# A change to a kernel

A Trainium2 kernel in raw Bass. Each change is traced through the code before it is run; then its result is given, and at the end why.

## The inputs

From the reference program:

~~~python
kernel_name = 'mk_gnn_preln_d2_gnn_r64_388e84'
~~~

The reference program's inputs, by name, type and shape:

~~~text
x: float32 [50000, 256]
src: int32 [12500]
dst: int32 [12500]
edge_attr_64: float32 [12500, 64]
edge_weight: float32 [12500]
L0_gnn_ln_g: float32 [256]
L0_gnn_ln_b: float32 [256]
L0_gnn_Wq: float32 [256, 256]
L0_gnn_bq: float32 [256]
L0_gnn_Wk: float32 [256, 256]
L0_gnn_bk: float32 [256]
L0_gnn_Wv: float32 [256, 256]
L0_gnn_bv: float32 [256]
L0_gnn_Wo: float32 [256, 256]
L0_gnn_bo: float32 [256]
L0_gnn_Wdk: float32 [256, 64]
L0_gnn_bdk: float32 [256]
L0_gnn_Wdv: float32 [256, 64]
L0_gnn_bdv: float32 [256]
L1_gnn_W: float32 [256, 256]
L1_gnn_b: float32 [256]
L1_gnn_W1: float32 [256, 256]
L1_gnn_b1: float32 [256]
L1_gnn_W2: float32 [256, 256]
L1_gnn_b2: float32 [256]
~~~

## The kernel

This version passes the check below. Parts that the changes do not touch are left out, as marked.

~~~python
from contextlib import ExitStack
import concourse.bass as bass
from concourse import mybir
P = 128
D = 256
R = 64
N = 50000
E = 12500
KC = D // P
EC = -(-E // P)
ET = E - (EC - 1) * P
G = 4
GN = G * P
# ... lines 14 to 29 stand in the diff
F32 = mybir.dt.float32
BF16 = mybir.dt.bfloat16
F16 = mybir.dt.float16
I32 = mybir.dt.int32
ALU = mybir.AluOpType
ACT = mybir.ActivationFunctionType
class Step:
    def __init__(self, off, reg=None, unroll=1):
        self.off, self.reg, self.unroll = off, reg, unroll
    def back(self, n):
        return Step(self.off - n, self.reg, self.unroll)
    def within(self, count):
        return self.reg is not None or 0 <= self.off < count
    def past(self, n):
        return self.reg is not None or self.off >= n
    def value(self, add=0, times=1):
        if self.reg is None:
            return (self.off + add) * times
        return self.reg * (self.unroll * times) + (self.off + add) * times
    def slot(self, ring):
        return self.off % ring
    def pair(self):
        return self.off // 2 % 2
    def turns(self, ring, times=16, add=1):
        if self.reg is None:
            return times * (self.off // ring + add)
        return self.reg * (times * (self.unroll // ring)) + times * (self.off // ring + add)
def run_steps(eng, count, depth, unroll, warm, body):
    first = -(-(depth + warm) // unroll)
    last = (count - 1) // unroll
    for s in range(first * unroll):
        body(Step(s))
    with eng.Fori(first, last) as reg:
        for u in range(unroll):
            body(Step(u, reg, unroll))
    for s in range(last * unroll, count + depth):
        body(Step(s))
def build(nc, x, src, dst, edge_attr, edge_weight, ln_g, ln_b, Wq, bq, Wk, bk, Wv, bv, Wo, bo,
          Wdk, bdk, Wdv, bdv, W, b, W1, b1, W2, b2, out):
    ctx = ExitStack()
    with ctx:
        def sb(name, shape, dt=F32):
            return ctx.enter_context(nc.sbuf_tensor(name, shape, dt))
        def ring(name, n, shape, dt=F32):
            return [sb(f"{name}{i}", shape, dt) for i in range(n)]
        def sem(name):
# ... lines 76 to 89 stand in the diff
        minus_half = sb("minus_half", [P, 2 * G])
        half_pi = sb("half_pi", [P, 1])
# ... lines 92 to 94 left out
        def place(taken, shape, dt=F32):
# ... lines 96 to 99 left out
            at0 = taken[0]
# ... lines 101 to 110 left out
        def temp(shape, dt=F32):
            return place(early, shape, dt)
# ... lines 113 to 131 left out
        e_rows = temp([EC, 3, P])
        e_rowf = temp([EC, 2, P])
# ... lines 134 to 141 stand in the diff
        ckey = temp([P, EC, 2])
        valid = sb("valid", [P, EC])
        edge_no = temp([P, EC], I32)
        away = temp([P, EC])
# ... lines 146 to 185 stand in the diff
        mv = ring("mv_", 2, [P, 4, 2])
        ve = ring("ve_", 2, [P, 4, 1])
        rs = ring("rs_", 2, [P, 4, 1])
        nb = ring("nb_", 2, [P, 4, 1])
        zT = ring("zT_", 2, [P, 2 * KC, P])
        aT = ring("aT_", 2, [R + 1, P])
# ... lines 192 to 195 left out
        at = ring("at_", 2, [P, 1])
        sa = ring("sa_", 2, [P, 1])
        aa = ring("aa_", 2, [P, 1])
        EQ = ring("eq_", 2, [P, P])
        MSG = ring("msg_", 2, [P, D])
# ... lines 201 to 216 stand in the diff
            return t[:, 2 * i:2 * i + 2, :].rearrange("p a d -> p (a d)").rearrange("p (a d) -> p a d", a=4)
        C0 = [halved(CG[1], i)[:, 0:2, :] for i in range(2)]
        X1e = [halved(CG[1], i)[:, 2:4, :] for i in range(2)]
        H1e = [halved(CG[2], i)[:, 0:2, :] for i in range(2)]
# ... lines 221 to 237 stand in the diff
        X1 = [part(G * D) for _ in range(8)]
        H = [part(G * D) for _ in range(2)]
        H1 = [part(G * D) for _ in range(2)]
# ... lines 241 to 254 stand in the diff
                eng.wait_ge(s, v)
            if not all(isinstance(v, int) for _, v in waits):
                eng.sem_inc(s_pass)
        block = ctx.enter_context(nc.Block())
        @block.sync
        def _(sp):
            sp.wait_ge(s_zero, 1)
            full = (EC - 1) * P
            for i, t in enumerate((src, dst, edge_weight)):
                to = e_rows[:, i, :] if t.dtype == F32 else e_rows[:, i, :].bitcast(I32)
# ... lines 265 to 272 left out
            with nc.allow_non_contiguous_dma(reason="256 numbers, one a partition"):
                for t, v in ((g_col, ln_g), (b_col, ln_b), (b0_col, b), (b1_col, b1)):
                    sp.dma_start(t[:, :], v.rearrange("(c p) -> p c", p=P)).then_inc(s_ldw, 16)
            for i, v in enumerate((bq, bk, bv, b2)):
                sp.dma_start(rows3[:, i * D:(i + 1) * D],
                             v.rearrange("(a d) -> a d", a=1).broadcast_to([3, D])).then_inc(s_ldw, 16)
# ... lines 279 to 294 stand in the diff
                    n = k.off if k.reg is None else None
                    rows = ET if n == EC - 1 else P
                    if k.past(4):
                        pass_on(sp, (m_T, k.value(-3)))
                    sp.dma_start(attr[k.slot(4)][0:rows, :],
                                 edge_attr[bass.ds(k.value(0, P), rows), :]).then_inc(m_attr[k.slot(4)], 16)
                    if k.past(4):
                        pass_on(sp, (m_eq, k.value(-3)))
# ... lines 303 to 309 stand in the diff
                    rows = E - (EP - 1) * 2 * P if k.reg is None and k.off == EP - 1 else 2 * P
# ... lines 311 to 318 left out
            def nodes(s):
                k = s
                if k.within(NG):
                    parts = GT if k.reg is None and k.off == NG - 1 else P
# ... lines 323 to 336 stand in the diff
        @block.gpsimd
        def _(pool):
            c = [0]
            def link(ins):
                c[0] += 1
                ins.then_inc(s_const, 1)
                pool.wait_ge(s_const, c[0])
            link(pool.memset(ones[:, :], 1.0))
            link(pool.memset(before[:, 0:P], 1.0))
            link(pool.affine_select(out=identity[:, :], in_=ones[:, :], compare_op=ALU.is_equal, fill=0.0,
# ... lines 347 to 361 stand in the diff
                width = var.shape[1]
# ... lines 363 to 371 stand in the diff
            def messages(s):
                k = s
                pair, half = k.pair(), k.slot(2)
# ... lines 375 to 393 left out
                if k.within(EC):
                    w = [(m_UB, k.value(1)), (m_idx, k.turns(2, 1))]
# ... lines 396 to 404 stand in the diff
                k = s
                q = k.slot(2)
# ... lines 407 to 418 stand in the diff
                k = s.back(5)
                if k.within(EP):
# ... lines 421 to 444 stand in the diff
            run_steps(pool, NG, NODE_STEPS, 8, 4, nodes)
        @block.vector
        def _(dve):
            c = [0]
            def link(ins):
                c[0] += 1
# ... lines 451 to 465 stand in the diff
                link(dve.memset(aT[i][R:R + 1, :], 1.0))
# ... lines 467 to 481 left out
            link(dve.tensor_scalar(key_i[:, :, :], node_i[:, :, :], 9, 2, ALU.logical_shift_right,
# ... lines 483 to 492 stand in the diff
            link(dve.tensor_tensor(ew_part[:, :, 2], ew_f[:, :], ew_part[:, :, 0], ALU.subtract))
# ... lines 494 to 505 left out
            def col(t, k, i=None):
                if i is not None:
                    return t[:, bass.ds(k.value(0), 1), i]
                at0 = t[:, bass.ds(k.value(0), 1)]
# ... lines 510 to 550 stand in the diff
            for i in range(2):
                link(dve.tensor_copy(piece[:, :], part3[:, :]))
# ... lines 553 to 562 stand in the diff
                return t[(slice(None), bass.ds(k.value(0), 2), *i)]
            def indices(k):
                dve.tensor_copy(ib[k.pair()][:, :, :], pair_of(look, k, slice(None))).then_inc(m_ib, 1)
            def messages(s):
# ... lines 567 to 609 left out
                if m.within(EC):
# ... lines 611 to 613 left out
                    dve.tensor_tensor_reduce(junk_e[:, :], EQ[q][:, :], lower, 1.0, 0.0, ALU.mult, ALU.add,
                                             cnt[m.pair()][:, q:q + 1]).then_inc(m_cnt, 1)
                    dve.wait_ge(m_aa, m.value(1))
                    dve.scalar_tensor_tensor(MSG[q][:, :], bank[:, 2 + q, D:2 * D], aa[q][:, 0:1], DS[q][:, D:2 * D],
# ... lines 618 to 636 stand in the diff
                if last:
                    dve.wait_ge(m_fst, f.turns(2, 1))
                    if f.past(4):
# ... lines 640 to 648 stand in the diff
            run_steps(dve, EC, MESSAGE_STEPS, 4, 4, messages)
            dve.wait_ge(m_xh, EC)
# ... lines 651 to 658 stand in the diff
                z = v.slot(2)
                if v.within(EP):
                    dve.wait_ge(n_rs, v.value(1))
                    dve.scalar_tensor_tensor(nb[z][:, 0:2, :], mv[z][:, 0:2, 0:1], -1.0,
                                             rs[z][:, 0:2, :], ALU.mult, ALU.mult).then_inc(n_nb, 1)
# ... lines 664 to 673 stand in the diff
                        ins = dve.tensor_scalar(EQ2[q][:, i, :], row_s[q][:, :],
                                                src_f[:, bass.ds(a.value(0, 2) + i, 1)], None, ALU.is_equal)
                    ins.then_inc(n_eq, 1)
                    dve.wait_ge(n_x1, a.value(1))
# ... lines 678 to 733 stand in the diff
                if v.within(NG + 2):
                    r = s.back(3)
                    dve.wait_ge(g_rs, v.value(1))
# ... lines 737 to 747 left out
                if a.within(NG):
                    dve.wait_ge(g_x[a.slot(4)], a.turns(4))
                    for j in range(G):
# ... lines 751 to 759 stand in the diff
                if a.within(NG + 2):
                    ins.then_inc(g_st, 1)
# ... lines 762 to 766 left out
                    dve.tensor_scalar(b_ve[a.slot(2)][:, :, :], b_mv[a.slot(2)][:, :, 1:2], EPS, None,
                                      ALU.add).then_inc(g_ve, 1)
                k = s.back(4)
                if k.within(NG):
# ... lines 771 to 786 stand in the diff
            act.wait_ge(s_cos, 1)
# ... lines 788 to 797 left out
            act.wait_ge(s_pre_pe, 6)
            act.activation(w_t[:, :, :].rearrange("p k d -> p (k d)"), bank[:, 3, :], ACT.Copy)
# ... lines 800 to 814 stand in the diff
                k = s.back(10)
                if k.within(EC):
                    act.wait_ge(m_U, k.value(1))
# ... lines 818 to 878 left out
            def nodes(s):
# ... lines 880 to 907 left out
                if k.within(NG):
# ... lines 909 to 914 left out
                    ins.then_inc(g_rT, 1)
# ... lines 916 to 922 stand in the diff
                t = e_rows[:, 2, :] if i == 2 else e_rowf[:, i, :]
                ins = pe.transpose(bank[:, 0, i * P:i * P + EC], t, identity[0:EC, 0:EC])
            ins.then_inc(s_pre_pe, 1)
# ... lines 926 to 939 left out
                                       identity[:, :])
# ... lines 941 to 962 stand in the diff
                                    b_col[:, k:k + 1].broadcast_to([P, 3]), wq_t[:, i, k, :],
                                    start=(k == 0), stop=(k == KC - 1))
            ins.then_inc(s_pre_pe, 1)
# ... lines 966 to 1081 left out
def kernel(**inputs):
# ... lines 1083 to 1087 left out
    for name in _INS:
        a = np.ascontiguousarray(inputs[name])
        arrays[f"in_{name}_dram"] = a
        args.append(nc.dram_tensor(f"in_{name}_dram", a.shape, mybir.dt.from_np(a.dtype), kind="ExternalInput").ap())
    args.append(nc.dram_tensor("out_0_dram", (N, D), F32, kind="ExternalOutput").ap())
# ... lines 1093 to 1095 left out
~~~

## The check

Each version is built for the chip and then run in the instruction-level simulator with its race detector on. The run must end, and the outputs must be finite and agree with the reference within bounds. A version can fail by a data race, a semaphore race, a deadlock, NaN or inf, wrong values, a read of memory that it has not written, or a refusal by the build. The simulator fills memory that was never written with NaN and refuses most reads of bytes that still belong to an earlier tile.

## Change 1, to the kernel above

~~~diff
--- before.py
+++ after.py
@@ -14,16 +14,14 @@
 NG = -(-N // GN)
 GT = (N - (NG - 1) * GN) // G
 COLS = NG * G
-SLOTS = -(-2 * E // P) * P
-SPARE = 8
-IDLE0 = SLOTS
-DUMP0 = IDLE0 + SPARE * P
+ROWS = NG * GN
+assert ROWS - N >= P
 MESSAGE_STEPS = 11
 PAIR_STEPS = 5
 NODE_STEPS = 9
 EP = EC // 2
-FILL = 4
-ROWS = -(-(DUMP0 + P) // (FILL * P)) * FILL * P
+FILLS_FIRST = 60
+FILLS_STEP = 5
 CUTOFF = 5.0
 EPS = 1e-5
 PI = 3.14159265358979
@@ -76,14 +74,13 @@
             return ctx.enter_context(nc.semaphore(name))
         def sems(name, n):
             return [sem(f"{name}_{i}") for i in range(n)]
-        sums = nc.dram_tensor("sums_dram", (ROWS, 2 * D), F32).ap()
-        halves = sums.rearrange("r (h d) -> (r h) d", h=2)
-        table = nc.dram_tensor("table_dram", (P * COLS, 2), F32).ap()
+        sums0 = nc.dram_tensor("sums0_dram", (ROWS, D), F32).ap()
+        sums1 = nc.dram_tensor("sums1_dram", (ROWS, D), F32).ap()
+        table = nc.dram_tensor("table_dram", (P * COLS, 1), F32).ap()
         bank = ctx.enter_context(nc.psum_tensor("bank", [P, 8, 512], F32))
         identity = sb("identity", [P, P])
         before = sb("before", [P, 2 * P])
         lower = before[:, P:]
-        upper = sb("upper", [P, P])
         ones = sb("ones", [P, P])
         ones3 = sb("ones3", [3, P], BF16)
         leave3 = sb("leave3", [3, 2])
@@ -134,8 +131,8 @@
         src_f = sb("src_f", [P, EC])
         dst_f = sb("dst_f", [P, EC])
         ew_f = sb("ew_f", [P, EC])
-        look = sb("look", [P, EC, 4], I32)
-        node_i, at_i = look[:, :, 0:2], look[:, :, 2:4]
+        look = sb("look", [P, EC, 3], I32)
+        node_i = look[:, :, 0:2]
         key_i = temp([P, EC, 2], I32)
         key_j = temp([P, EC, 2], I32)
         pkey = temp([P, EC, 2])
@@ -146,40 +143,36 @@
         cut = sb("cut", [P, EC])
         ew_part = temp([P, EC, 3])
         ew_low = [temp([P, EC], BF16) for _ in range(3)]
-        ends_d = sb("ends_d", [P, EC, 2])
+        off_d = sb("off_d", [P, EC])
+        off_s = sb("off_s", [P, EC])
+        norm = sb("norm", [P, EC])
         dump_f = sb("dump_f", [P, 1])
-        dump2_f = sb("dump2_f", [P, 1])
         dump_i = sb("dump_i", [P, 1], I32)
         iota_c = temp([P, COLS], F16)
         iota_p = temp([P, P], F16)
         iota_i = temp([P, COLS], I32)
-        touched = temp([P, COLS])
-        running = temp([P, COLS])
-        idle_f = temp([P, COLS])
-        idle_i = temp([P, COLS], I32)
-        slot_i = sb("slot_i", [P, COLS], I32)
-        pair_f = temp([P, COLS, 2])
         deg1 = temp([P, COLS])
         root = temp([P, COLS])
         turn = temp([P, COLS])
+        some = temp([P, COLS])
+        dinv = sb("dinv", [P, COLS])
         dinv2 = sb("dinv2", [P, COLS])
-        base = sb("base", [P, 1])
-        hot_p = [temp([P, 5, P], BF16) for _ in range(2)]
-        hot_c = [temp([P, 2, COLS], BF16) for _ in range(2)]
-        ew_now = [temp([P, 3]) for _ in range(2)]
+        hot_p = [temp([P, 4, P], BF16) for _ in range(4)]
+        hot_c = [temp([P, COLS], BF16) for _ in range(4)]
+        ew_now = [temp([P, 3]) for _ in range(4)]
         s_ld, s_ldw, s_rows = sem("s_ld"), sem("s_ldw"), sem("s_rows")
         s_const, s_dve, s_pre_pe = sem("s_const"), sem("s_dve"), sem("s_pre_pe")
-        s_fill, s_table = sem("s_fill"), sem("s_table")
+        s_fill, s_fill1, s_table = sem("s_fill"), sem("s_fill1"), sem("s_table")
         s_hot, s_hotw, s_hotmm, s_pass = sem("s_hot"), sem("s_hotw"), sem("s_hotmm"), sem("s_pass")
         s_fillrow, s_tab_sb, s_cos, s_zero = sem("s_fillrow"), sem("s_tab_sb"), sem("s_cos"), sem("s_zero")
         s_deg, s_rsq = sem("s_deg"), sem("s_rsq")
-        s_endsf, s_scan, s_turned, s_ready = sem("s_endsf"), sem("s_scan"), sem("s_turned"), sem("s_ready")
+        s_endsf, s_turned, s_ready = sem("s_endsf"), sem("s_turned"), sem("s_ready")
         CG = ring("cg_", 3, [P, G, 2 * D])
-        fill_row = CG[0]
+        fill_b, fill_0 = CG[0][:, 0:2, :], CG[0][:, 2:4, :]
         X2 = [CG[1][:, i, :].rearrange("p (a d) -> p a d", a=2) for i in range(4)]
         H2 = [CG[2][:, i, :].rearrange("p (a d) -> p a d", a=2) for i in range(4)]
         Z2 = ring("z2_", 2, [P, 2, D])
-        ib = ring("ib_", 2, [P, 2, 4], I32)
+        ib = ring("ib_", 2, [P, 2, 3], I32)
         attr = ring("attr_", 4, [P, R])
         row_d = ring("row_d_", 4, [P, P], I32)
         st = ring("st_", 2, [P, 4, 6])
@@ -201,16 +194,15 @@
         ST = ring("stt_", 2, [P, KC, P])
         UB4 = sb("ub4", [P, 4, D])
         UB = [UB4[:, i, :] for i in range(4)]
-        tab_d = ring("tab_d_", 2, [P, 2, 2])
+        tab_d = ring("tab_d_", 2, [P, 2, 1])
         cnt = ring("cnt_", 2, [P, 2])
-        dif = ring("dif_", 2, [P, 2])
         fst = ring("fst_", 2, [P, 2])
         sidx = ring("sidx_", 2, [P, 2], I32)
         m_ib, m_row, m_attr = sem("m_ib"), sems("m_row", 4), sems("m_attr", 4)
         m_x, m_tab = sems("m_x", 4), sems("m_tab", 2)
         (m_st, m_mv, m_ve, m_rs, m_nb, m_h, m_z, m_xh, m_T, m_zT, m_aT, m_D, m_qkv, m_ds, m_kd, m_at, m_sa, m_aa,
-         m_eq, m_cnt, m_dif, m_fst, m_idx, m_msg, m_S, m_ST, m_U, m_UB, m_keep) = [
-            sem("m_" + n) for n in ("st mv ve rs nb h z xh T zT aT D qkv ds kd at sa aa eq cnt dif fst idx msg S ST U "
+         m_eq, m_cnt, m_fst, m_idx, m_msg, m_S, m_ST, m_U, m_UB, m_keep) = [
+            sem("m_" + n) for n in ("st mv ve rs nb h z xh T zT aT D qkv ds kd at sa aa eq cnt fst idx msg S ST U "
                                     "UB keep").split()]
         m_sc = sem("m_sc")
         def halved(t, i):
@@ -221,17 +213,13 @@
         EQ2 = [halved(CG[2], i)[:, 2:4, :] for i in range(2)]
         EN = ring("en_", 2, [P, 2, 2 * P])
         sidx2 = ring("sidx2_", 4, [P, 2], I32)
-        ic = ring("ic_", 2, [P, 2, 2], I32)
+        ic = ring("ic_", 2, [P, 2], I32)
         row_s = ring("row_s_", 2, [P, 2 * P], I32)
-        tab_s = ring("tab_s_", 2, [P, 2, 2])
-        nr = ring("nr_", 2, [P, 2])
-        nr2 = ring("nr2_", 2, [P, 2])
         cnt2 = ring("cnt2_", 2, [P, 2])
-        dif2 = ring("dif2_", 2, [P, 2])
         fst2 = ring("fst2_", 4, [P, 2])
-        n_ic, n_row, n_c0, n_tab, n_sc = sem("n_ic"), sems("n_row", 2), sems("n_c0", 2), sems("n_tab", 2), sem("n_sc")
-        (n_x1, n_st, n_mv, n_ve, n_rs, n_nb, n_h, n_eq, n_cnt, n_nr, n_nr2, n_en, n_fst, n_dif, n_idx, n_U, n_UB) = [
-            sem("n_" + n) for n in "x1 st mv ve rs nb h eq cnt nr nr2 en fst dif idx U UB".split()]
+        n_ic, n_row, n_c0, n_sc = sem("n_ic"), sems("n_row", 2), sems("n_c0", 2), sem("n_sc")
+        (n_x1, n_st, n_mv, n_ve, n_rs, n_nb, n_h, n_eq, n_cnt, n_en, n_fst, n_idx, n_U, n_UB) = [
+            sem("n_" + n) for n in "x1 st mv ve rs nb h eq cnt en fst idx U UB".split()]
         def part(width):
             return place(late, [P, width])
         X = [part(G * D) for _ in range(4)]
@@ -241,14 +229,15 @@
         AG = [part(G * D) for _ in range(2)]
         hT = [part(KC * GN) for _ in range(2)]
         rT = [part(KC * GN) for _ in range(2)]
-        CG = CG + [part(2 * G * D).rearrange("p (j d) -> p j d", j=G)]
-        bi = ring("bi_", 2, [P, 2 * G], I32)
+        rooms = [t[:, 2 * i:2 * i + 2, :].rearrange("p a d -> p (a d)") for t in CG for i in range(2)]
+        S0 = rooms[2:6]
+        S1 = rooms[0:2] + [part(G * D) for _ in range(2)]
         b_st = ring("b_st_", 2, [P, 2 * G, 6])
         b_mv = ring("b_mv_", 2, [P, 2 * G, 2])
         b_ve, b_rs, b_nb = (ring(f"b_{n}_", 2, [P, 2 * G, 1]) for n in ("ve", "rs", "nb"))
-        g_x, g_cg, g_out = sems("g_x", 4), sems("g_cg", 4), sems("g_out", 8)
-        (g_bi, g_st, g_mv, g_ve, g_rs, g_rsd, g_nb, g_h, g_xh, g_x1, g_h1, g_ag, g_T, g_hT, g_m1, g_rT, g_m2, g_fin) = [
-            sem("g_" + n) for n in "bi st mv ve rs rsd nb h xh x1 h1 ag T hT m1 rT m2 fin".split()]
+        g_x, g_s0, g_s1, g_out = sems("g_x", 4), sems("g_s0", 4), sems("g_s1", 4), sems("g_out", 8)
+        (g_st, g_mv, g_ve, g_rs, g_rsd, g_nb, g_h, g_xh, g_x1, g_h1, g_ag, g_T, g_hT, g_m1, g_rT, g_m2, g_fin) = [
+            sem("g_" + n) for n in "st mv ve rs rsd nb h xh x1 h1 ag T hT m1 rT m2 fin".split()]
         s_end2 = sem("s_end2")
         def pass_on(eng, *waits):
             for s, v in waits:
@@ -279,16 +268,18 @@
             for i, v in enumerate((bdk, bdv)):
                 sp.dma_start(wd_t[R:R + 1, i * D:(i + 1) * D], v.rearrange("(a d) -> a d", a=1)).then_inc(s_ldw, 16)
             sp.wait_ge(s_zero, 2)
-            for r in range(FILL):
-                sp.dma_start(fill_row[:, r, 0:D],
+            rows_b = fill_b.rearrange("p a d -> p (a d)")
+            rows_0 = fill_0.rearrange("p a d -> p (a d)")
+            for r in range(G):
+                sp.dma_start(rows_b[:, r * D:(r + 1) * D],
                              bo.rearrange("(a d) -> a d", a=1).broadcast_to([P, D])).then_inc(s_fillrow, 16)
-            sp.wait_ge(s_fillrow, 16 * FILL)
-            to = sums.rearrange("(p k r) d -> p k (r d)", p=P, r=FILL)
-            for k in range(ROWS // (FILL * P)):
-                sp.dma_start(to[:, k, :], fill_row[:, :, :].rearrange("p r d -> p (r d)")).then_inc(s_fill, 16)
+            def group(t, k, parts=P):
+                return t[bass.ds(k.value(0, GN), parts * G), :].rearrange("(p j) d -> p (j d)", j=G)
+            sp.wait_ge(s_fillrow, 16 * G)
+            for i in range(FILLS_FIRST):
+                sp.dma_start(group(sums0, Step(i)), rows_b).then_inc(s_fill, 16)
             sp.wait_ge(s_tab_sb, 1)
-            sp.dma_start(table.rearrange("(p c) k -> p (c k)", p=P),
-                         pair_f[:, :, :].rearrange("p c k -> p (c k)")).then_inc(s_table, 16)
+            sp.dma_start(table.rearrange("(p c) k -> p (c k)", p=P), dinv[:, :]).then_inc(s_table, 16)
             def load_edges(s):
                 k = s
                 if k.within(EC):
@@ -303,7 +294,13 @@
                     sp.dma_start(row_d[k.slot(4)][:, 0:rows],
                                  dst[bass.ds(k.value(0, P), rows)].rearrange("(a e) -> a e", a=1)
                                  .broadcast_to([P, rows])).then_inc(m_row[k.slot(4)], 16)
-            run_steps(sp, EC, 0, 4, 4, load_edges)
+                    sp.dma_start(group(sums1, k), rows_0).then_inc(s_fill1, 16)
+                    if k.reg is None:
+                        at0 = FILLS_FIRST + FILLS_STEP * k.off
+                        for i in range(at0, min(at0 + FILLS_STEP, NG)):
+                            sp.dma_start(group(sums0, Step(i)), rows_b).then_inc(s_fill, 16)
+            assert NG == EC and NG - FILLS_FIRST <= 8 * FILLS_STEP
+            run_steps(sp, EC, 0, 4, 8, load_edges)
             def load_src(s):
                 k = s
                 if k.within(EP):
@@ -323,14 +320,26 @@
                     if k.past(4):
                         pass_on(sp, (g_xh, k.value(-3)))
                     sp.dma_start(X[k.slot(4)][0:parts, :],
-                                 x[bass.ds(k.value(0, GN), parts * G), :].rearrange("(p j) d -> p (j d)", j=G)
-                                 ).then_inc(g_x[k.slot(4)], 16)
+                                 group(x, k, parts)).then_inc(g_x[k.slot(4)], 16)
+                    if not k.past(1):
+                        sp.wait_ge(n_idx, EP)
+                        sp.wait_ge(n_U, EP)
+                    if k.past(4):
+                        pass_on(sp, (g_x1, k.value(-3)))
+                    sp.dma_start(S0[k.slot(4)][0:parts, :], group(sums0, k, parts)).then_inc(g_s0[k.slot(4)], 16)
+                k = s.back(2)
+                if k.within(NG):
+                    parts = GT if k.reg is None and k.off == NG - 1 else P
+                    if not k.past(1):
+                        sp.wait_ge(n_sc, 32 * EP)
+                    if k.past(4):
+                        pass_on(sp, (g_ag, k.value(-3)))
+                    sp.dma_start(S1[k.slot(4)][0:parts, :], group(sums1, k, parts)).then_inc(g_s1[k.slot(4)], 16)
                 k = s.back(STORE)
                 if k.within(NG):
                     parts = GT if k.reg is None and k.off == NG - 1 else P
                     pass_on(sp, (g_fin, k.value(1)))
-                    sp.dma_start(out[bass.ds(k.value(0, GN), parts * G), :].rearrange("(p j) d -> p (j d)", j=G),
-                                 X1[k.slot(8)][0:parts, :]).then_inc(g_out[k.slot(8)], 16)
+                    sp.dma_start(group(out, k, parts), X1[k.slot(8)][0:parts, :]).then_inc(g_out[k.slot(8)], 16)
             run_steps(sp, NG, STORE + 1, 8, 4, nodes)
             for q in range(8):
                 sp.wait_ge(g_out[q], 16 * ((NG - q + 7) // 8))
@@ -347,15 +356,11 @@
                                     base=0, pattern=[[-1, P]], channel_multiplier=1))
             link(pool.affine_select(out=lower, in_=ones[:, :], compare_op=ALU.is_gt, fill=0.0,
                                     base=0, pattern=[[-1, P]], channel_multiplier=1))
-            link(pool.affine_select(out=upper[:, :], in_=ones[:, :], compare_op=ALU.is_gt, fill=0.0,
-                                    base=0, pattern=[[1, P]], channel_multiplier=-1))
             link(pool.iota(edge_no[:, :], [[P, EC]], base=0, channel_multiplier=1))
             link(pool.iota(iota_i[:, :], [[1, COLS]], base=0, channel_multiplier=0))
-            link(pool.iota(idle_i[:, :], [[0, COLS // SPARE], [1, SPARE]], base=IDLE0, channel_multiplier=SPARE))
-            link(pool.iota(dump_i[:, :], [[0, 1]], base=2 * DUMP0, channel_multiplier=2))
+            link(pool.iota(dump_i[:, :], [[0, 1]], base=N, channel_multiplier=1))
             link(pool.memset(minus_half[:, :], -0.5))
             last_node = pool.to_reg(N - 1)
-            last_half = pool.to_reg(2 * ROWS - 1)
             last_row = pool.to_reg(ROWS - 1)
             last_entry = pool.to_reg(P * COLS - 1)
             def inv_sqrt(var, to, ready, done, k):
@@ -363,9 +368,9 @@
                 pool.wait_ge(ready, k.value(1))
                 pool.tensor_tensor(to, var, minus_half[:, 0:width].rearrange("p (a b) -> p a b", b=1),
                                    ALU.pow).then_inc(done, 1)
-            def scatter_add(idx, rows, done):
-                pool.indirect_dma_start(halves, bass.IndirectOffsetOnAxis(idx, 0), rows, None,
-                                        bounds_check=last_half, compute_op=ALU.add).then_inc(done, 16)
+            def scatter_add(sums, idx, rows, done):
+                pool.indirect_dma_start(sums, bass.IndirectOffsetOnAxis(idx, 0), rows, None,
+                                        bounds_check=last_row, compute_op=ALU.add).then_inc(done, 16)
             def gather(to, table, idx, bound, done):
                 pool.indirect_dma_start(to, None, table, bass.IndirectOffsetOnAxis(idx, 0), bounds_check=bound,
                                         oob_is_err=True).then_inc(done, 16)
@@ -396,9 +401,9 @@
                     if k.past(1):
                         w.append((m_sc, k.value(0, 16)))
                     else:
-                        w.append((s_fill, 16 * (ROWS // (FILL * P))))
+                        w.append((s_fill, 16 * NG))
                     pass_on(pool, *w)
-                    scatter_add(sidx[k.pair()][:, k.slot(2):k.slot(2) + 1], UB[k.slot(4)], m_sc)
+                    scatter_add(sums0, sidx[k.pair()][:, k.slot(2):k.slot(2) + 1], UB[k.slot(4)], m_sc)
             run_steps(pool, EC, MESSAGE_STEPS, 4, 4, messages)
             pool.wait_ge(m_sc, 16 * EC)
             def messages2(s):
@@ -407,12 +412,10 @@
                 if k.within(EP):
                     w = [(n_ic, k.value(1))]
                     if k.past(2):
-                        w += [(n_x1, k.value(-1)), (n_nr, k.value(-1)), (n_dif, k.value(-1))]
+                        w.append((n_x1, k.value(-1)))
                     pass_on(pool, *w)
                     for i in range(2):
-                        gather(C0[q][:, i, :], halves, ic[q][:, i, 0:1], last_half, n_c0[q])
-                    for i in range(2):
-                        gather(tab_s[q][:, i, :], table, ic[q][:, i, 1:2], last_entry, n_tab[q])
+                        gather(C0[q][:, i, :], sums0, ic[q][:, i:i + 1], last_row, n_c0[q])
                 k = s.back(1)
                 if k.within(EP):
                     inv_sqrt(ve[k.slot(2)][:, 0:2, :], rs[k.slot(2)][:, 0:2, :], n_ve, n_rs, k)
@@ -421,24 +424,13 @@
                     w = [(n_UB, k.value(1)), (n_idx, k.value(1))]
                     if k.past(1):
                         w.append((n_sc, k.value(0, 32)))
+                    else:
+                        w.append((s_fill1, 16 * NG))
                     pass_on(pool, *w)
                     for i in range(2):
-                        scatter_add(sidx2[k.slot(4)][:, i:i + 1], UB[2 * k.slot(2) + i], n_sc)
+                        scatter_add(sums1, sidx2[k.slot(4)][:, i:i + 1], UB[2 * k.slot(2) + i], n_sc)
             run_steps(pool, EP, PAIR_STEPS, 4, 4, messages2)
-            pool.wait_ge(n_sc, 32 * EP)
             def nodes(s):
-                k = s.back(1)
-                if k.within(NG):
-                    w = []
-                    if k.slot(2) == 0:
-                        w.append((g_bi, k.turns(2, 1)))
-                    if k.past(4):
-                        w.append((g_ag, k.value(-3)))
-                    pass_on(pool, *w)
-                    for j in range(G):
-                        at0 = k.slot(2) * G + j
-                        gather(CG[k.slot(4)][:, j, :], sums, bi[k.pair()][:, at0:at0 + 1], last_row,
-                               g_cg[k.slot(4)])
                 k = s
                 if k.within(NG + 2):
                     inv_sqrt(b_ve[k.slot(2)][:, :, :], b_rs[k.slot(2)][:, :, :], g_ve, g_rs, k)
@@ -451,15 +443,13 @@
                 ins.then_inc(s_dve, 1)
                 dve.wait_ge(s_dve, c[0])
             dve.memset(e_rows[:, :, :], 0.0).then_inc(s_zero, 1)
-            dve.memset(fill_row[:, :, :], 0.0).then_inc(s_zero, 1)
+            dve.memset(fill_0, 0.0).then_inc(s_zero, 1)
             link(dve.memset(half_pi[:, :], PI / 2))
             link(dve.memset(ones3[:, :], 1.0))
-            dve.wait_ge(s_const, 10)
+            dve.wait_ge(s_const, 8)
             link(dve.tensor_copy(iota_c[:, :], iota_i[:, :]))
             link(dve.tensor_copy(iota_p[:, :], iota_i[:, 0:P]))
-            link(dve.tensor_copy(idle_f[:, :], idle_i[:, :]))
             link(dve.tensor_copy(dump_f[:, :], dump_i[:, :]))
-            link(dve.tensor_scalar(dump2_f[:, :], dump_f[:, :], 1.0, None, ALU.add))
             link(dve.tensor_scalar(valid[:, :], edge_no[:, :], float(E), None, ALU.is_lt))
             link(dve.tensor_scalar(leave3[:, :], before[0:3, P:P + 2], -1.0, None, ALU.mult))
             for i in range(2):
@@ -483,10 +473,12 @@
                                    ALU.logical_shift_left))
             link(dve.tensor_scalar(key_j[:, :, :], node_i[:, :, :], G - 1, None, ALU.bitwise_and))
             link(dve.tensor_tensor(ckey[:, :, :], key_i[:, :, :], key_j[:, :, :], ALU.add))
-            link(dve.scalar_tensor_tensor(at_i[:, :, :], pkey[:, :, :], float(COLS), ckey[:, :, :], ALU.mult, ALU.add))
+            link(dve.scalar_tensor_tensor(look[:, :, 2], pkey[:, :, 0], float(COLS), ckey[:, :, 0], ALU.mult, ALU.add))
+            for t, ends in ((off_d, dst_f), (off_s, src_f)):
+                link(dve.tensor_scalar(t[:, :], ends[:, :], dump_f[:, 0:1], None, ALU.subtract))
+                link(dve.tensor_tensor(t[:, :], t[:, :], valid[:, :], ALU.mult))
             link(dve.tensor_scalar(away[:, :], valid[:, :], -1000.0, 1000.0, ALU.mult, ALU.add))
-            for i in range(2):
-                link(dve.tensor_tensor(pkey[:, :, i], pkey[:, :, i], away[:, :], ALU.add))
+            link(dve.tensor_tensor(pkey[:, :, 1], pkey[:, :, 1], away[:, :], ALU.add))
             dve.tensor_copy(ib[0][:, :, :], look[:, 0:2, :]).then_inc(m_ib, 1)
             link(dve.tensor_copy(ew_low[0][:, :], ew_f[:, :]))
             link(dve.tensor_copy(ew_part[:, :, 0], ew_low[0][:, :]))
@@ -510,41 +502,30 @@
                 return at0 if len(t.shape) == 2 else at0.rearrange("p a b -> p (a b)")
             def hot(s):
                 k = s
-                q = k.slot(2)
-                if k.past(2):
-                    dve.wait_ge(s_hotmm, k.value(-1))
-                for i in (1, 0):
-                    dve.tensor_scalar(hot_p[q][:, i, :], iota_p[:, :], col(pkey, k, i), None, ALU.is_equal)
-                    if i == 1:
-                        dve.tensor_copy(ew_now[q][:, :], ew_part[:, bass.ds(k.value(0), 1), :]
-                                        .rearrange("p a b -> p (a b)")).then_inc(s_hot, 1)
-                    ins = dve.tensor_scalar(hot_c[q][:, i, :], iota_c[:, :], col(ckey, k, i), None, ALU.is_equal)
-                ins.then_inc(s_hot, 1)
-            run_steps(dve, EC, 0, 2, 2, hot)
+                q = k.slot(4)
+                if k.past(4):
+                    dve.wait_ge(s_hotmm, k.value(-3))
+                dve.tensor_scalar(hot_p[q][:, 0, :], iota_p[:, :], col(pkey, k, 1), None, ALU.is_equal)
+                dve.tensor_copy(ew_now[q][:, :], ew_part[:, bass.ds(k.value(0), 1), :]
+                                .rearrange("p a b -> p (a b)")).then_inc(s_hot, 1)
+                dve.tensor_scalar(hot_c[q][:, :], iota_c[:, :], col(ckey, k, 1), None, ALU.is_equal)
+                dve.tensor_scalar(hot_p[q][:, 1, :], iota_p[:, :], col(pkey, k, 1), col(ew_part, k, 0),
+                                  ALU.is_equal, ALU.mult).then_inc(s_hot, 1)
+            run_steps(dve, EC, 0, 4, 4, hot)
             dve.wait_ge(s_hotmm, EC)
-            link(dve.tensor_scalar(touched[:, :], bank[:, 1, 0:COLS], 1.0, None, ALU.min))
             link(dve.tensor_scalar(deg1[:, :], bank[:, 2, 0:COLS], 1.0, None, ALU.add))
-            link(dve.tensor_scalar(dinv2[:, :], deg1[:, :], 0.0, None, ALU.is_gt))
+            link(dve.tensor_scalar(some[:, :], deg1[:, :], 0.0, None, ALU.is_gt))
             dve.tensor_scalar(deg1[:, :], deg1[:, :], 1e-30, None, ALU.max).then_inc(s_deg, 1)
-            dve.tensor_tensor_scan(running[:, :], ones[:, 0:1].broadcast_to([P, COLS]), touched[:, :], 0.0,
-                                   ALU.mult, ALU.add).then_inc(s_scan, 1)
-            dve.wait_ge(s_pre_pe, 8)
-            link(dve.tensor_scalar(base[:, :], bank[:, 3, 0:1], -1.0, None, ALU.add))
-            link(dve.scalar_tensor_tensor(running[:, :], running[:, :], base[:, :], idle_f[:, :], ALU.add,
-                                          ALU.subtract))
-            link(dve.tensor_tensor(running[:, :], running[:, :], touched[:, :], ALU.mult))
-            link(dve.tensor_tensor(running[:, :], running[:, :], idle_f[:, :], ALU.add))
-            link(dve.tensor_copy(slot_i[:, :], running[:, :]))
-            link(dve.tensor_scalar(pair_f[:, :, 0], running[:, :], 2.0, None, ALU.mult))
             dve.wait_ge(s_rsq, 1)
             link(dve.reciprocal(root[:, :], root[:, :]))
             link(dve.tensor_tensor(turn[:, :], root[:, :], root[:, :], ALU.mult))
             link(dve.tensor_tensor(turn[:, :], turn[:, :], deg1[:, :], ALU.mult))
             link(dve.tensor_scalar(turn[:, :], turn[:, :], -0.5, 1.5, ALU.mult, ALU.add))
             link(dve.tensor_tensor(root[:, :], root[:, :], turn[:, :], ALU.mult))
-            link(dve.tensor_tensor(pair_f[:, :, 1], root[:, :], dinv2[:, :], ALU.mult))
-            dve.tensor_tensor(dinv2[:, :], pair_f[:, :, 1], pair_f[:, :, 1], ALU.mult).then_inc(s_tab_sb, 1)
-            dve.wait_ge(s_pre_pe, 9)
+            dve.tensor_tensor(dinv[:, :], root[:, :], some[:, :], ALU.mult).then_inc(s_tab_sb, 1)
+            dve.wait_ge(s_tab_sb, 1)
+            link(dve.tensor_tensor(dinv2[:, :], dinv[:, :], dinv[:, :], ALU.mult))
+            dve.wait_ge(s_pre_pe, 8)
             link(dve.tensor_copy(part3[:, D * 3:], rows3[:, D * 3:]))
             link(dve.tensor_tensor(part3[:, 0:2 * D], rows3[:, 0:2 * D], bank[0:3, 4, :], ALU.add))
             link(dve.tensor_tensor(part3[:, 2 * D:3 * D], rows3[:, 2 * D:3 * D], bank[0:3, 5, 0:D], ALU.add))
@@ -553,10 +534,9 @@
                 link(dve.scalar_tensor_tensor(part3[:, :], piece[:, :], leave3[:, i:i + 1], part3[:, :], ALU.mult,
                                               ALU.add))
             link(dve.tensor_copy(bias3[:, :], part3[:, :]))
-            dve.wait_ge(s_pre_pe, 10)
+            dve.wait_ge(s_pre_pe, 9)
             link(dve.tensor_copy(w01[:, :, :].rearrange("p k d -> p (k d)"), bank[:, 6, :]))
             dve.tensor_tensor(b01_col[:, :], b1_col[:, :], bank[:, 7, 0:KC], ALU.add).then_inc(s_ready, 1)
-            dve.wait_ge(s_table, 16)
             for i in range(2):
                 link(dve.memset(mv[i][:, 2:4, :], 0.0))
             def pair_of(t, k, *i):
@@ -618,19 +598,12 @@
                                              ALU.mult, ALU.mult).then_inc(m_msg, 1)
                 last = f.within(EC) and f.slot(2) == 1
                 z, first = f.pair(), f.back(1)
-                if last:
-                    dve.tensor_scalar(dif[z][:, :], pair_of(ends_d, first, 0), dump_f[:, 0:1], None,
-                                      ALU.subtract).then_inc(m_dif, 1)
                 if h.within(EC):
                     dve.tensor_tensor(kept[:, bass.ds(h.value(0), 1), :].rearrange("p a d -> p (a d)"),
                                       X2[h.slot(4)][:, 0, :], H2[h.slot(4)][:, 0, :], ALU.add).then_inc(m_xh, 1)
                 if last:
-                    dve.wait_ge(m_dif, f.turns(2, 1))
-                    dve.scalar_tensor_tensor(fst[z][:, :], cnt[z][:, :], 0.5, dif[z][:, :], ALU.is_lt,
+                    dve.scalar_tensor_tensor(fst[z][:, :], cnt[z][:, :], 0.5, pair_of(off_d, first), ALU.is_lt,
                                              ALU.mult).then_inc(m_fst, 1)
-                    if f.reg is None and f.off == EC - 1:
-                        dve.wait_ge(m_fst, f.turns(2, 1))
-                        link(dve.tensor_tensor(fst[z][:, :], fst[z][:, :], pair_of(valid, first), ALU.mult))
                 if t.within(EC):
                     dve.wait_ge(m_T, t.value(1))
                     dve.tensor_copy(aT[t.slot(2)][0:R, :], bank[0:R, 7, 0:P]).then_inc(m_aT, 1)
@@ -640,9 +613,9 @@
                         dve.wait_ge(m_sc, f.value(-3, 16))
                     dve.tensor_scalar(sidx[z][:, :], fst[z][:, :], dump_f[:, 0:1], None, ALU.add).then_inc(m_idx, 1)
                 if a.within(EC) and a.slot(2) == 1:
-                    pass_on(dve, (m_tab[a.pair()], a.turns(4, 32)))
-                    dve.tensor_copy(pair_of(ends_d, a.back(1), slice(None)), tab_d[a.pair()][:, :, :]
-                                    ).then_inc(m_keep, 1)
+                    dve.wait_ge(m_tab[a.pair()], a.turns(4, 32))
+                    dve.tensor_tensor(pair_of(norm, a.back(1)), tab_d[a.pair()][:, :, 0],
+                                      pair_of(ew_f, a.back(1)), ALU.mult).then_inc(m_keep, 1)
                 n = s.back(-1)
                 if n.within(EC) and n.slot(2) == 0:
                     indices(n)
@@ -651,8 +624,7 @@
             def cols(t, k, *i):
                 return t[(slice(None), bass.ds(k.value(0, 2), 2), *i)]
             def ends(k):
-                dve.tensor_copy(ic[k.slot(2)][:, :, 0], cols(ends_d, k, 0))
-                dve.tensor_copy(ic[k.slot(2)][:, :, 1], cols(look, k, 3)).then_inc(n_ic, 1)
+                dve.tensor_copy(ic[k.slot(2)][:, :], cols(look, k, 0)).then_inc(n_ic, 1)
             ends(Step(0))
             def messages2(s):
                 v = s.back(2)
@@ -664,10 +636,9 @@
                 a = s.back(1)
                 q = a.slot(2)
                 if a.within(EP):
-                    w = [(n_c0[q], a.turns(2, 32))]
+                    dve.wait_ge(n_c0[q], a.turns(2, 32))
                     if a.past(2):
-                        w.append((n_h, a.value(-1)))
-                    pass_on(dve, *w)
+                        dve.wait_ge(n_h, a.value(-1))
                     dve.tensor_tensor(X1e[q], cols(kept, a, slice(None)), C0[q], ALU.add).then_inc(n_x1, 1)
                     dve.wait_ge(n_row[q], a.turns(2))
                     for i in range(2):
@@ -678,56 +649,43 @@
                     for i in range(2):
                         ins = dve.bn_stats(st[q][:, i, :], X1e[q][:, i, :])
                     ins.then_inc(n_st, 1)
-                    dve.wait_ge(n_tab[q], a.turns(2, 32))
-                    dve.tensor_tensor(nr[q][:, :], tab_s[q][:, :, 1], cols(ew_f, a), ALU.mult).then_inc(n_nr, 1)
-                    pass_on(dve, (n_st, a.value(1)))
-                    for i in range(2):
-                        ins = dve.bn_aggr(mv[q][:, i, :], st[q][:, i, :])
-                    ins.then_inc(n_mv, 1)
-                    dve.wait_ge(n_nr, a.value(1))
-                    dve.tensor_tensor(nr2[q][:, :], nr[q][:, :], cols(ends_d, a, 1), ALU.mult).then_inc(n_nr2, 1)
-                    dve.wait_ge(n_mv, a.value(1))
-                    dve.tensor_scalar(ve[q][:, 0:2, :], mv[q][:, 0:2, 1:2], EPS, None, ALU.add).then_inc(n_ve, 1)
                     dve.wait_ge(n_eq, a.value(1))
                     dve.tensor_tensor_reduce(junk_e[:, :], EQ2[q][:, 0, 0:P], lower, 1.0, 0.0, ALU.mult, ALU.add,
                                              cnt2[q][:, 0:1])
+                    pass_on(dve, (n_st, a.value(1)))
+                    for i in range(2):
+                        ins = dve.bn_aggr(mv[q][:, i, :], st[q][:, i, :])
+                    ins.then_inc(n_mv, 1)
                     dve.tensor_tensor_reduce(junk[:, :], EQ2[q][:, 1, :], before[:, :], 1.0, 0.0, ALU.mult,
                                              ALU.add, cnt2[q][:, 1:2]).then_inc(n_cnt, 1)
-                    dve.tensor_scalar(dif2[q][:, :], tab_s[q][:, :, 0], dump_f[:, 0:1], None,
-                                      ALU.subtract).then_inc(n_dif, 1)
-                    dve.wait_ge(n_nr2, a.value(1))
+                    dve.wait_ge(n_mv, a.value(1))
+                    dve.tensor_scalar(ve[q][:, 0:2, :], mv[q][:, 0:2, 1:2], EPS, None, ALU.add).then_inc(n_ve, 1)
                     if a.past(2):
                         dve.wait_ge(n_U, a.value(-1))
                     for i in range(2):
-                        ins = dve.tensor_scalar(EN[q][:, i, :], EQ2[q][:, i, :], nr2[q][:, i:i + 1], None, ALU.mult)
-                        if i == 0:
-                            dve.wait_ge(n_cnt, a.value(1))
-                            dve.wait_ge(n_dif, a.value(1))
-                            dve.scalar_tensor_tensor(fst2[a.slot(4)][:, :], cnt2[q][:, :], 0.5, dif2[q][:, :], ALU.is_lt,
-                                                     ALU.mult).then_inc(n_fst, 1)
+                        ins = dve.tensor_scalar(EN[q][:, i, :], EQ2[q][:, i, :],
+                                                norm[:, bass.ds(a.value(0, 2) + i, 1)], None, ALU.mult)
                     ins.then_inc(n_en, 1)
-                    if a.reg is None and a.off == EP - 1:
-                        dve.wait_ge(n_fst, a.value(1))
-                        link(dve.tensor_tensor(fst2[a.slot(4)][:, :], fst2[a.slot(4)][:, :], cols(valid, a), ALU.mult))
+                    dve.wait_ge(n_cnt, a.value(1))
+                    dve.scalar_tensor_tensor(fst2[a.slot(4)][:, :], cnt2[q][:, :], 0.5, cols(off_s, a), ALU.is_lt,
+                                             ALU.mult).then_inc(n_fst, 1)
                 k = s.back(3)
                 if k.within(EP):
                     dve.wait_ge(n_fst, k.value(1))
                     if k.past(4):
                         dve.wait_ge(n_sc, k.value(-3, 32))
-                    dve.tensor_scalar(sidx2[k.slot(4)][:, :], fst2[k.slot(4)][:, :], dump2_f[:, 0:1], None,
+                    dve.tensor_scalar(sidx2[k.slot(4)][:, :], fst2[k.slot(4)][:, :], dump_f[:, 0:1], None,
                                       ALU.add).then_inc(n_idx, 1)
                 k = s.back(-1)
                 if k.within(EP):
                     if k.past(2):
-                        dve.wait_ge(n_c0[k.slot(2)], k.back(2).turns(2, 32))
+                        pass_on(dve, (n_c0[k.slot(2)], k.back(2).turns(2, 32)))
                     ends(k)
             run_steps(dve, EP, PAIR_STEPS, 4, 4, messages2)
             dve.wait_ge(n_x1, EP)
             dve.sem_inc(s_end2)
             for i in range(2):
                 link(dve.memset(b_mv[i][:, :, :], 0.0))
-            def rows4(t):
-                return t.rearrange("p (j d) -> p j d", j=G)
             def nodes(s):
                 a, v, h = s, s.back(1), s.back(2)
                 z = v.slot(2)
@@ -751,9 +709,8 @@
                         ins = dve.bn_stats(b_st[a.slot(2)][:, j, :], X[a.slot(4)][:, j * D:(j + 1) * D])
                 if h.within(NG):
                     dve.wait_ge(g_xh, h.value(1))
-                    dve.wait_ge(g_cg[h.slot(4)], h.turns(4, 16 * G))
-                    dve.tensor_tensor(rows4(X1[h.slot(8)]), rows4(X1[h.slot(8)]), CG[h.slot(4)][:, :, 0:D],
-                                      ALU.add).then_inc(g_x1, 1)
+                    dve.wait_ge(g_s0[h.slot(4)], h.turns(4))
+                    dve.tensor_tensor(X1[h.slot(8)], X1[h.slot(8)], S0[h.slot(4)], ALU.add).then_inc(g_x1, 1)
                     dve.wait_ge(g_x1, h.value(1))
                     for j in range(G):
                         ins = dve.bn_stats(b_st[a.slot(2)][:, G + j, :], X1[h.slot(8)][:, j * D:(j + 1) * D])
@@ -771,16 +728,19 @@
                     dve.wait_ge(g_h1, k.value(1))
                     if k.past(2):
                         dve.wait_ge(g_T, k.value(-1))
-                    dve.tensor_tensor(rows4(AG[k.slot(2)]), rows4(H1[k.slot(2)]), CG[k.slot(4)][:, :, D:2 * D],
-                                      ALU.add).then_inc(g_ag, 1)
+                    dve.wait_ge(g_s1[k.slot(4)], k.turns(4))
+                    for j in range(G):
+                        at0 = slice(j * D, (j + 1) * D)
+                        ins = dve.scalar_tensor_tensor(AG[k.slot(2)][:, at0], S1[k.slot(4)][:, at0],
+                                                       dinv[:, bass.ds(k.value(0, G) + j, 1)],
+                                                       H1[k.slot(2)][:, at0], ALU.mult, ALU.add)
+                    ins.then_inc(g_ag, 1)
                 k = s.back(8)
                 if k.within(NG):
                     dve.wait_ge(g_m2, k.value(1))
                     to = 4 + 2 * k.slot(2)
                     dve.tensor_tensor(X1[k.slot(8)], X1[k.slot(8)],
                                       bank[:, to:to + 2, :].rearrange("p a b -> p (a b)"), ALU.add).then_inc(g_fin, 1)
-                if a.within(NG) and a.slot(2) == 0:
-                    dve.tensor_copy(bi[a.pair()][:, :], slot_i[:, bass.ds(a.value(0, G), 2 * G)]).then_inc(g_bi, 1)
             run_steps(dve, NG, NODE_STEPS, 8, 4, nodes)
         @block.scalar
         def _(act):
@@ -800,15 +760,15 @@
             act.wait_ge(s_pre_pe, 7)
             act.activation(wd_t[0:R, :], bank[0:R, 0, :], ACT.Copy).then_inc(s_turned, 1)
             def hot(s):
-                q = s.slot(2)
+                q = s.slot(4)
                 act.wait_ge(s_hot, s.value(0, 2) + 1)
-                if s.past(2):
-                    act.wait_ge(s_hotmm, s.value(-1))
-                for i in range(3):
-                    ins = act.activation(hot_p[q][:, 2 + i, :], hot_p[q][:, 1, :], ACT.Copy,
+                if s.past(4):
+                    act.wait_ge(s_hotmm, s.value(-3))
+                for i in (1, 2):
+                    ins = act.activation(hot_p[q][:, 1 + i, :], hot_p[q][:, 0, :], ACT.Copy,
                                          scale=ew_now[q][:, i:i + 1])
                 ins.then_inc(s_hotw, 1)
-            run_steps(act, EC, 0, 2, 2, hot)
+            run_steps(act, EC, 0, 4, 4, hot)
             act.wait_ge(s_deg, 1)
             act.activation(root[:, :], deg1[:, :], ACT.Sqrt).then_inc(s_rsq, 1)
             def messages(s):
@@ -916,7 +876,7 @@
             run_steps(act, NG, NODE_STEPS, 8, 4, nodes)
         @block.tensor
         def _(pe):
-            pe.wait_ge(s_const, 5)
+            pe.wait_ge(s_const, 4)
             pe.wait_ge(s_rows, 96)
             pe.wait_ge(s_endsf, 1)
             for i in range(3):
@@ -941,22 +901,15 @@
             ins.then_inc(s_pre_pe, 1)
             def hot(s):
                 k = s
-                q = k.slot(2)
-                pe.wait_ge(s_hot, k.value(1, 2))
+                q = k.slot(4)
                 first, last = k.reg is None and k.off == 0, k.reg is None and k.off == EC - 1
-                for i in range(2):
-                    pe.matmul(bank[:, 1, 0:COLS], hot_p[q][:, i, :], hot_c[q][:, i, :], start=first and i == 0,
-                              stop=last and i == 1)
-                pe.wait_ge(s_hotw, k.value(1))
                 for i in range(3):
-                    ins = pe.matmul(bank[:, 2, 0:COLS], hot_p[q][:, 2 + i, :], hot_c[q][:, 1, :],
+                    pe.wait_ge(*((s_hot, k.value(1, 2)) if i == 0 else (s_hotw, k.value(1))))
+                    ins = pe.matmul(bank[:, 2, 0:COLS], hot_p[q][:, 1 + i, :], hot_c[q][:, :],
                                     start=first and i == 0, stop=last and i == 2)
                 ins.then_inc(s_hotmm, 1)
-            run_steps(pe, EC, 0, 2, 2, hot)
+            run_steps(pe, EC, 0, 4, 4, hot)
             pe.wait_ge(s_turned, 1)
-            pe.wait_ge(s_scan, 1)
-            pe.matmul(bank[:, 3, 0:1], upper[:, :], running[:, COLS - 1:COLS], start=True,
-                      stop=True).then_inc(s_pre_pe, 1)
             for i in range(3):
                 for k in range(KC):
                     ins = pe.matmul(bank[0:3, 4 + i // 2, (i % 2) * D:(i % 2 + 1) * D],
~~~

### Trace

1. Hunks in order.
- Constants: `ROWS = NG * GN`; `FILLS_FIRST = 60`, `FILLS_STEP = 5`.
- DRAM: `sums`/`halves` become `sums0`, `sums1`; `table` becomes one column wide; `upper` goes.
- SBUF: `look`, `ib` drop to three entries; `off_d`, `off_s`, `norm`, `dinv`, `some` are new; slot tables go; `hot_p`, `hot_c`, `ew_now` become rings of four.
- `fill_b`, `fill_0` are halves of `CG[0]`; `s_fill1`, `g_s0`, `g_s1` are new; `S0`, `S1` replace the fourth `CG` and `bi`.
- SP: fills are spread out; node loads of both sums are plain DMAs.
- Pool: fewer constants, no table gather in pairs, no node gather.
- DVE: `hot`, degree prologue, first-occurrence arithmetic, `norm`, pair and node bodies.
- ACT and PE: `hot` over slot 4; the prefix matmul goes (bank 3).

2. Sizes. EC = 98, ET = 84, NG = 98, GT = 336/4 = 84, COLS = 392, EP = 49, ROWS = 50176. Dump rows are N + p, 50000 to 50127, under `last_row` 50175. The last node group reads 84·4 = 336 rows from 49664, ending at 49999, so no dump row reaches an output.

3. Are all rows of `sums0` filled? Groups 0..59 come first. `run_steps(sp, EC, 0, 4, 8, load_edges)` gives first = 2, last = 24, so steps 0..7 are unrolled. Step 0 fills 60..64; step 7 has at0 = 95 and fills 95..97. Tail steps 96 and 97 have at0 = 540 and 545, empty ranges. The total is 98, which matches `s_fill` at 16·98. `sums1` gets one group per edge step, 98 again, matching `s_fill1`.

4. Can the fill wait deadlock? SP step 7 needs `m_T` and `m_eq` at 4, items 0..3. The first scatter sits at Pool step 11, and DVE waits on `m_sc` only for `f.past(4)`. Items 0..3 need no scatter. `s_fill1` is awaited only in `messages2`, after SP can finish its edge steps. No cycle.

5. Fill sources. `fill_0` is memset under `s_zero`, and SP waits for 2. `fill_b` gets four DMAs of 256 floats, and `s_fillrow` is awaited at 64. Each half is 2·512 = 1024 floats, equal to G·D. `S1[0:2]` later overwrites `CG[0]`; SP first waits `n_sc` 32·49, whose scatters followed the `s_fill1` wait, and `s_fill` preceded all `m_sc`. Ordered.

6. Constant counters. Pool links are ones, before, identity, lower, edge_no, iota_i, dump_i, minus_half: 8. DVE waits 8; PE waits 4, with identity and lower inside. `s_pre_pe` loses one increment, and the later waits move 9→8 and 10→9. ACT's waits of 6 and 7 lie before the removed one.

7. `hot`. Loops: 0..3 unrolled, registers 1..23, tail 96 and 97. DVE at k = 4 waits `s_hotmm` 1, so item 0 is consumed. ACT reads `hot_p[..,0]` and `ew_now`; PE waits `s_hotw` k+1 before the last two matmuls, so `s_hotmm` also covers ACT. PE's first matmul waits `s_hot` 2(k+1), after index 1 and `hot_c`. ACT starts at 2k+1. Indices 1, 2, 3 carry parts 0, 1, 2, inside the four. The two pointer scalars are both F32, so they have the same dtype, as the Trainium skill's VectorE page requires. Bank 2 starts at off 0 and stops at off 97.

8. Degree. `dinv = root * some` increments `s_tab_sb`, which DVE and SP both await; `dinv2` is its square, linked. `dinv` has 392 columns and `table` 128·392 rows of one. The removed `dve.wait_ge(s_table, 16)` could have guarded reuse of the temporary `pair_f`; `dinv` is permanent. Does Pool's table gather wait for `s_table`? Those lines are left out; `m_ib` for pair 0 is incremented before the removed wait, so an ordering of the first gather through `m_ib` never came from DVE's wait. It stays unseen.

9. Indices. The old `ic` gathered through `ends_d`, loaded from end 0's table entry, and the s table used `look` 3, end 1. So end 0 is dst. `look[:, :, 2]` uses key 0, `ic` takes node 0, and degree uses key 1. Consistent. The largest entry is 50175, exact in fp32. Invalid edges have off = 0 and go to the dump row; `ew_f` is 0 there from the zeroed rows, so `norm` is 0.

10. Arithmetic of the second sum. Formerly each edge carried dinv_s·ew·dinv_d. Now `norm` is dinv_d·ew, and the node phase multiplies `S1` by `dinv[:, 4k+j]`. Node 512k + 4p + j has partition p and column 4k + j, as `key_i` (shift 9, left 2) plus the low two bits gives. Untouched nodes read zero in `sums1` and bo in `sums0`, the old idle row's contents.

11. First-occurrence on DVE. `fst` formerly waited `m_dif`, which came after the `cnt` reduction. Is `cnt` now covered? The skill's VectorE page warns that same-engine read after write needs a semaphore. `m_cnt` is still incremented, but no printed line waits for it, and f's distance from m lies in left-out lines. This cannot be closed from print. In pairs the equivalent is explicit: `dve.wait_ge(n_cnt, a.value(1))` before `fst2`.

12. Pair body. C0 reuse waits `n_x1` k−1; `ic` reuse waits `n_c0`. `ve` waits `n_mv`, EN waits `n_eq` (earlier) and `n_U` a−1. `sidx2` waits `n_fst`. Both scatters of a pair touch the same dump row if a partition goes to the dump in both columns, and no wait lies between them, so that rests on the inputs; real rows are unique across the pair through `before`.

13. Node loads. `S0[0]` overwrites `CG[1]` after `n_idx` 49 and `n_U` 49. EQ2 readers feed `fst2`→`n_idx` and EN→`n_U`; H1e and X1e precede the U matmuls. `n_U` also follows `n_c0`, which follows `m_sc` 16·98, so reading `sums0` is ordered. At k = 4, `S0[0]` waits `g_x1` 1; `S1[0]` waits `g_ag` 1. DVE waits `g_s0`/`g_s1` at 16(k//4+1): item 97 gives 400, slot 1's 25 loads. Partitions 84 up hold old finite data in the last group.

14. Cycle in nodes? SP step s waits `g_ag` of item s−6, done at DVE step s−2, which needs X of s−2 and `S1` of s−6, loaded at SP step s−4. All earlier. Space: the late area swaps 2048 floats for 2·1024; the temporaries shrink.

15. Weighing. No printed line yields a fault. The open places are the `cnt` read after `m_dif` vanished, Pool's wait for `s_table`, and a dump row met by both scatters of a pair; a failure at the first or the last would be a race. The riskiest visible new access is `S0` landing on `CG[1]`/`CG[2]`, closed by `sp.wait_ge(n_idx, EP)` with `sp.wait_ge(n_U, EP)`. The forecast is a pass.

Verdict before the run: it passes the check (chance of passing: 76 in 100).

### Result

The version passed the check.

## Why change 1 passed

A near version deadlocked:

~~~text
DeadlockException: Deadlock detected!
simulate(): machine quiescent with 16 timeline(s) still parked — deadlock:
  The program has branches, so an instruction said to be still to come may never run.
  Core 0: PL is stuck at I-825 (DMACopy, kernel.py:372): s_fill (Sem106) is 1280 and must be >= 1568. Everything found on this core that adds to it has run; SP I-177 (DMACopy, kernel.py:301) is the last in program order.
  Core 0: DVE is stuck at I-1976 (TensorScalarPtr, kernel.py:551): m_rs (Sem140) is 11 and must be >= 12. PL I-832 (TensorTensor, kernel.py:369) would add 1, but comes 4 instructions after I-825, where PL is stuck; 12 more instructions would add to it.
[cut]
~~~

From that version to this one:

~~~diff
--- before.py
+++ after.py
@@ -301,5 +301,5 @@
                             sp.dma_start(group(sums0, Step(i)), rows_b).then_inc(s_fill, 16)
             assert NG == EC and NG - FILLS_FIRST <= 8 * FILLS_STEP
-            run_steps(sp, EC, 0, 4, 4, load_edges)
+            run_steps(sp, EC, 0, 4, 8, load_edges)
             def load_src(s):
                 k = s
~~~

The place most likely to break is the spread-out filling of `sums0`. The first scatter waits for `(s_fill, 16 * NG)`, which is 1568, but 38 of the 98 fills sit inside `load_edges`. They are issued only under `if k.reg is None`, so only in steps written outside the loop.

With `run_steps(sp, EC, 0, 4, 8, load_edges)`, `first` is 2. Steps 0 to 7 are unrolled and issue up to 8 times 5 fills, cut off at 98: groups 60 to 97. Tail steps 96 and 97 add none.

With a warm value of 4, `first` is 1. Only steps 0 to 3 are unrolled, issuing groups 60 to 79. That makes 80 fills and 80 · 16 = 1280, exactly the value in the message. Pool waits for 1568 for ever, and DVE's `m_rs` wait hangs behind Pool. The near version's `assert` allows for 8 steps but does not look at the warm argument.

The eight steps are also reachable before the first scatter: SP step 7 needs `m_T` and `m_eq` at 4, and DVE's printed `m_sc` wait needs a scatter only from item 4 on. The rule comes from `run_steps` and the guard in the code; the message confirms the count.

The trace in hindsight. The forecast was right. Step 3 decided it, by computing `first` = 2 and counting 60 plus 38 fills; step 4 added that the eighth unrolled step does not need a scatter. Step 11 left the `cnt` read open after the `m_dif` wait went, and step 8 left Pool's wait for `s_table` open; both rest on left-out lines. The pass settles them for the simulator only, and a chip run was not run. Step 14 did not follow the store's `g_fin` wait, since `STORE` is not printed.

To carry over. When work is moved into a loop body under a guard that only unrolled steps meet, compute how many steps the loop helper really unrolls and compare the total of increments with the wait. An assert that names the step count does not tie it to the helper's argument.
